# A change to a kernel

A Trainium2 kernel in raw Bass. Each change is traced through the code before it is run; then its result is given, and at the end why.

## The inputs

From the reference program:

~~~python
kernel_name = 'mk_prb_d1_jaxref_r4_186c12'
_drawn_inputs = setup_inputs
def setup_inputs(seed: int=0):
    np.random.seed(seed)
    _w = jnp.asarray
    def _L0_attn_setup():
        import jax, jax.numpy as jnp
        import numpy as np
        B, N, DIM, H = (2, 512, 256, 16)
        DH = DIM // H
        SCALE = DH ** (-0.5)
        def _rotary_emb(n, d, dtype):
            inv_freq = 1.0 / 10000.0 ** (jnp.arange(0, d, 2, dtype=jnp.float32) / d)
            freqs = jnp.outer(jnp.arange(n, dtype=jnp.float32), inv_freq)
            return jnp.concatenate([freqs, freqs], axis=-1).astype(dtype)
        def _rotate_half(x):
            x1, x2 = jnp.split(x, 2, axis=-1)
            return jnp.concatenate([-x2, x1], axis=-1)
        def _apply_rotary(freqs, t):
            return t * jnp.cos(freqs) + _rotate_half(t) * jnp.sin(freqs)
        key = jax.random.key(seed)
        ks = jax.random.split(key, 4)
        x = jax.random.normal(ks[0], (B, N, DIM), dtype=jnp.float32)
        Wq = jax.random.normal(ks[1], (DIM, DIM), dtype=jnp.float32) * DIM ** (-0.5)
        Wkv = jax.random.normal(ks[2], (DIM, DIM), dtype=jnp.float32) * DIM ** (-0.5)
        Wout = jax.random.normal(ks[3], (DIM, DIM), dtype=jnp.float32) * DIM ** (-0.5)
        bout = jnp.zeros((DIM,), dtype=jnp.float32)
        return {'x': x, 'Wq': Wq, 'Wkv': Wkv, 'Wout': Wout, 'bout': bout}
    _L0_attn_in = _L0_attn_setup()
    def _L0_ffn_setup():
        import jax, jax.numpy as jnp
        import numpy as np
        DIM = 256
        HIDDEN = 768
        SCALE = 1.0 / 127.0
        def _dequant(w_int, dtype):
            return w_int.astype(dtype) * jnp.asarray(SCALE, dtype)
        key = jax.random.key(seed)
        k_x, k_g, k_u, k_d = jax.random.split(key, 4)
        x = jax.random.normal(k_x, (4, 512, DIM), dtype=jnp.float32)
        w_gate = jax.random.randint(k_g, (HIDDEN, DIM), -127, 128, dtype=jnp.int32)
        w_up = jax.random.randint(k_u, (HIDDEN, DIM), -127, 128, dtype=jnp.int32)
        w_down = jax.random.randint(k_d, (DIM, HIDDEN), -127, 128, dtype=jnp.int32)
        return {'x': x, 'w_gate': w_gate, 'w_up': w_up, 'w_down': w_down}
    _L0_ffn_in = _L0_ffn_setup()
    _d = {'L0_attn_x': _L0_attn_in['x'], 'L0_attn_Wq': _L0_attn_in['Wq'], 'L0_attn_Wkv': _L0_attn_in['Wkv'], 'L0_attn_Wout': _L0_attn_in['Wout'], 'L0_attn_bout': _L0_attn_in['bout'], 'L0_ffn_w_gate': _L0_ffn_in['w_gate'], 'L0_ffn_w_up': _L0_ffn_in['w_up'], 'L0_ffn_w_down': _L0_ffn_in['w_down']}
    _x0 = _d['L0_attn_x']
    _d['L0_attn_x'] = jax.random.normal(jax.random.fold_in(jax.random.key(seed), 1), (4, 1024, 256), dtype=_x0.dtype)
    del _x0
    return _d
def setup_inputs(seed=0):
    import zlib
    import numpy as np
    out = dict(_drawn_inputs(seed))
    spreads = {'L0_attn_bout': (0.0, 0.8)}
    factors = {'L0_attn_Wq': 8.0, 'L0_attn_Wkv': 8.0, 'L0_attn_Wout': 8.0}
    for name, (base, spread) in spreads.items():
        noise = np.random.default_rng([zlib.crc32(name.encode()), seed]).standard_normal(out[name].shape)
        drawn = base * np.exp(spread * noise) if base else spread * noise
        out[name] = jnp.asarray(drawn.astype(out[name].dtype))
    for name, factor in factors.items():
        out[name] = (out[name] * factor).astype(out[name].dtype)
    return out
~~~

## The kernel

This version passes the check below. Parts that the changes do not touch are left out, as marked.

~~~python
from contextlib import ExitStack
import numpy as np
import concourse.bass as bass
from concourse import mybir
ALU = mybir.AluOpType
ACT = mybir.ActivationFunctionType
AX = mybir.AxisListType
F32 = mybir.dt.float32
BF16 = mybir.dt.bfloat16
FP16 = mybir.dt.float16
I32 = mybir.dt.int32
P = 128
BATCH, SEQ, DIM = 4, 1024, 256
HEADS, DH = 16, 16
HIDDEN = 768
EPS = 1e-5
DEQUANT = 1.0 / 127.0
H_SCALE = 0.25
CHUNK = 512
CT = CHUNK // P
CPB = SEQ // CHUNK
BT = SEQ // P
NCHUNK = BATCH * CPB
KD = DIM // P
KH = HIDDEN // P
HG = HEADS * DH // P
HPG = P // DH
PAIRS = BATCH * HEADS // 2
PPB = HEADS // 2
RING = 4
STEPS = BT
NPART = 2
PROD = 3 * DH
MPARTS = 3
ROWS = PROD + MPARTS
HEAD_ROWS = 64
W_TOP = 4096.0
M_UNIT = (2.0 ** 15, 2.0 ** 5, 1.0)
MAXES = 2 * BT
LEAD = 13
INV_AT = 4
COPY_O_AT = 1
TILE_SLOT = 3
FIRST_SLOT = 2
FIRST = FIRST_SLOT * STEPS + 1
TURNS = PAIRS // RING - 1
LAG = 10
TILES_FROM = (LAG - FIRST_SLOT) // RING
LAST = FIRST_SLOT + TURNS * RING
CREDIT = 2
QH = SEQ // CHUNK
PER_STEP = 2 * QH
PBUF = 4
TILE_INDEX = 2 * (TILE_SLOT + 1)
WHOLE = None
VALUES = {PBUF + n: divmod(n, 2) for n in range(2 * STEPS)}
LAST_VALUES = {n: VALUES[n] for n in range(PBUF, 14)} | {14: (5, WHOLE), 15: (6, WHOLE), 16: (7, WHOLE)}
LOOP_TILES = PAIRS - LAG
BACK_ROWS = P - 2 * DH
LATE_AT = {6: 22, 11: 23}
FRONT_AT = {0: 2, 1: 3, 2: 4, 4: 5, 7: 6, 8: 7, 13: 0, 14: 1}
GATE_BANKS = (6, 0)
LEAD_BANK = 2
LEAD_FROM = CPB
UNITS = KH - 2
def build(nc, x, w_q, w_kv, w_out, b_out, w_gate, w_up, w_down, rope, ident, out):
    xt = x.rearrange("b (t p) d -> b p t d", p=P)
    out_t = out.rearrange("b (t p) d -> b p t d", p=P)
    parts_d = nc.dram_tensor("parts_d", [2, BATCH * HEADS, NPART * DH, SEQ], FP16).ap()
    o_d = nc.dram_tensor("o_d", [BATCH, HG, P, SEQ], F32).ap()
    o_heads = o_d.rearrange("b g (h d) (q n) -> (b g h) d q n", d=DH, q=QH)
    inv_d = nc.dram_tensor("inv_d", [BATCH * HEADS, SEQ], F32).ap()
    inv_groups = inv_d.rearrange("(b g h) n -> b g h n", g=HG, h=HPG)
    with ExitStack() as ctx:
        def sb(name, shape, dt):
            return ctx.enter_context(nc.sbuf_tensor(name, shape, dt))
        def sem(name):
            return ctx.enter_context(nc.semaphore(name))
# ... lines 79 to 106 left out
        arena = sb("arena", [P, 15 * 1024], F32)
        side = sb("side", [P, 5 * CHUNK + 3 * KH * CHUNK // 2 + KD * HIDDEN], F32)
        used = [0]
        def carve(words, dt, pattern=None, room=arena, **dims):
            a = room[:, used[0]:used[0] + words]
            used[0] += words
            if dt != F32:
                a = a.bitcast(dt)
            return a.rearrange(pattern, **dims) if pattern else a
        int_g = carve(KD * HIDDEN, I32, "p (k n) -> p k n", k=KD)
        int_u = carve(KD * HIDDEN, I32, "p (k n) -> p k n", k=KD)
        int_d = carve(KH * DIM, I32, "p (k n) -> p k n", k=KH)
        xn = carve(CT * DIM, F32, "p (t d) -> p t d", t=CT)
        after_ints = used[0]
        xnT = carve(KD * CHUNK, F32, "p (k n) -> p k n", k=KD)
        used[0] = 0
        qk_hi = carve(CT * DIM, FP16, "p (g t n) -> p g t n", g=4, t=CT)
        x_hi = carve(CT * DIM // 2, FP16, "p (k t n) -> p k t n", k=KD, t=CT)
        assert used[0] <= KD * HIDDEN
        used[0] = KD * HIDDEN
        qk_lo = carve(CT * DIM, FP16, "p (g t n) -> p g t n", g=4, t=CT)
        x_lo = carve(CT * DIM // 2, FP16, "p (k t n) -> p k t n", k=KD, t=CT)
        assert used[0] <= 2 * KD * HIDDEN
        used[0] = after_ints
# ... lines 131 to 180 left out
        ps = ctx.enter_context(nc.psum_tensor("ps", [P, 8, CHUNK], F32))
# ... lines 182 to 189 left out
        wud_ready = sem("wud_ready")
# ... lines 191 to 201 left out
        rope_read = sem("rope_read")
# ... lines 203 to 216 left out
        silu_done = sem("silu_done")
        hid_done = sem("hid_done")
        hh_done = sem("hh_done")
        hl_done = sem("hl_done")
        x_hi_done = sem("x_hi_done")
        x_lo_done = sem("x_lo_done")
        x_turned = sem("x_turned")
# ... lines 224 to 277 left out
        def bank_proj(t):
            return ps[:, t, :]
        def bank_gate(j):
            return ps[:, GATE_BANKS[j % 2], :]
        def bank_up(j):
            return ps[:, GATE_BANKS[j % 2] + 1, :]
        def bank_x(k):
            return ps[:, 4 + k, :]
        def bank_down(c, t):
            if c < NCHUNK - 1:
                return ps[:, 4 + t // 2, (t % 2) * DIM:(t % 2 + 1) * DIM]
            return ps[:, 4 + t, 0:DIM]
        def lead_units(c):
            n = max(c - LEAD_FROM, 0) * UNITS
            return range(n, n + UNITS if c + 1 < NCHUNK else 2 * LEAD) if c >= LEAD_FROM else range(0)
        def with_tile(p):
            return p >= LAG
        def pair_base(p):
            return PER_STEP * STEPS * p + max(p - LAG, 0)
        def place(p, kt, j):
            n = PER_STEP * kt + j
            return pair_base(p) + n + (n >= TILE_INDEX) * with_tile(p)
        def tile_place(p):
            return pair_base(p) + TILE_INDEX
        def score_bank(n):
            return 4 + n % 3
        @block.sync
        def _(sp):
            def store_chunk(b, s):
                c = b * CPB + s
                sp.wait_ge(qk_turned, 32 * (c + 1))
                for g in range(4):
                    for k in range(NPART):
                        dst = parts_d[g // HG, bass.ds((b * HG + g % HG) * HPG, HPG), k * DH:(k + 1) * DH,
                                      s * CHUNK:(s + 1) * CHUNK]
                        sp.dma_start(dst, parts[:, k, g, :]).then_inc(parts_stored[g], 16)
            def turn_qk(c):
                if c:
                    for g in range(4):
                        sp.wait_ge(parts_stored[g], 16 * NPART * c)
                sp.wait_ge(qk_hi_done, CT * (c + 1))
                sp.dma_start_transpose(parts[:, 0, :, :].rearrange("p g (t n) -> p (g t) n", t=CT),
                                       qk_hi.rearrange("p g t n -> p (g t n)")).then_inc(qk_turned, 16)
                sp.wait_ge(qk_lo_done, CT * (c + 1))
                sp.dma_start_transpose(parts[:, 1, :, :].rearrange("p g (t n) -> p (g t) n", t=CT),
                                       qk_lo.rearrange("p g t n -> p (g t n)")).then_inc(qk_turned, 16)
            def turn_x(c):
                if c >= 2:
                    sp.wait_ge(up_done, KH * (c - 1))
                sp.wait_ge(x_hi_done, c)
                sp.dma_start_transpose(xh[c % 2].rearrange("p k (t n) -> p (k t) n", t=CT),
                                       x_hi.rearrange("p k t n -> p (k t n)")).then_inc(x_turned, 16)
                sp.wait_ge(x_lo_done, c)
                sp.dma_start_transpose(xl[c % 2].rearrange("p k (t n) -> p (k t) n", t=CT),
                                       x_lo.rearrange("p k t n -> p (k t n)")).then_inc(x_turned, 16)
            def load_pair(p, ring):
                if p % PPB == 0:
                    for g in range(4):
                        sp.wait_ge(parts_stored[g], 16 * NPART * CPB * (p // PPB + 1))
                for a in range(2):
                    top = HEAD_ROWS * a
                    q = parts_d[0, bass.ds(2 * p + a, 1), :, :].rearrange("o r n -> (o r) n")
                    k = parts_d[1, bass.ds(2 * p + a, 1), :, :].rearrange("o r n -> (o r) n")
                    for tile, first, part in ((qs, 0, q[0:DH, :]), (qs, DH, q), (ks, 0, k), (ks, 2 * DH, k[0:DH, :])):
                        n = part.shape[0]
                        sp.dma_start(tile[ring][top + first:top + first + n, :], part).then_inc(stacks_in[ring], 16)
            def turn_rows(p, slot):
                sp.wait_ge(msplit_done, p + 1)
                if p >= 2:
                    sp.wait_ge(m_in[(slot - 2) % RING], 32 * ((p - 2) // RING + 1))
                sp.dma_start_transpose(mrows[slot % 2][:, :, :], mparts[slot % 2][:, :]).then_inc(mturned, 16)
            def load_mrows(p, slot):
                sp.wait_ge(mturned, 16 * (p + 1))
                n = MPARTS * BT
                for a in range(2):
                    top = HEAD_ROWS * a + PROD
                    sp.dma_start(qs[slot % RING][top:top + MPARTS, :], mrows[slot % 2][a * n:(a + 1) * n, 0, :]
                                 ).then_inc(m_in[slot % RING], 16)
            def store_o(p, slot):
                sp.wait_ge(o_copied, p + 1)
                sp.dma_start(sums[slot % 2], osb[slot % 2][DH:DH + 32 * (PER_STEP - 1) + 1:32, :]
                             ).then_inc(o_stored[slot % 2], 16)
                for j in range(PER_STEP):
                    half, a = j // 2, j % 2
                    sp.dma_start(o_heads[bass.ds(2 * p + a, 1), :, half, :].rearrange("o d n -> (o d) n"),
                                 osb[slot % 2][32 * j:32 * j + DH, :]).then_inc(o_stored[slot % 2], 16)
            def store_inv(p, slot):
                sp.wait_ge(inv_done, p + 1)
                for half in range(QH):
                    tok = slice(half * CHUNK, (half + 1) * CHUNK)
                    sp.dma_start(inv_d[bass.ds(2 * p, 2), tok], invs[slot % 2][half * HEAD_ROWS:(half + 1) * HEAD_ROWS, :]
                                 ).then_inc(inv_stored[slot % 2], 16)
            def load_tile(b, t, k):
                tok = bass.ds(t * P, P)
                sp.dma_start(otile[k], o_d[bass.ds(b, 1), :, :, tok].rearrange("o g p n -> p (o g) n")
                             ).then_inc(tile_in[k], 16)
                for g in range(HG):
                    src = inv_groups[bass.ds(b, 1), g, :, tok].rearrange("o h n -> (o h) n")
                    sp.dma_start(itile[k][:, g, :], src.unsqueeze(1).to_broadcast((HPG, DH, P))
                                 ).then_inc(tile_in[k], 16)
            def store_res(b, t, n, k):
                if isinstance(n, int) and n >= LOOP_TILES:
                    sp.wait_ge(late_done, n - LOOP_TILES + 1)
                else:
                    sp.wait_ge(res_done, n + 1)
                sp.dma_start(out_t[bass.ds(b, 1), :, bass.ds(t, 1), :].rearrange("o p t d -> p (o t d)"),
                             res[k]).then_inc(res_free[k], 16)
            def load_x(c):
                sp.dma_start(x_all[:, c * CT:(c + 1) * CT, :],
                             xt[c // CPB][:, c % CPB * CT:(c % CPB + 1) * CT, :]).then_inc(x_in[c], 16)
# ... lines 388 to 422 left out
            def load_last(g, landed):
                rows = P if g == 0 else BACK_ROWS
                for k in range(CPB):
                    tok = slice(k * CHUNK, (k + 1) * CHUNK)
                    sp.dma_start(olast[k][0:rows, g, :], o_d[BATCH - 1, g, 0:rows, tok]).then_inc(landed, 16)
                    src = inv_groups[BATCH - 1, g, 0:rows // DH, tok]
                    sp.dma_start(ilast[k][0:rows, g, :], src.unsqueeze(1).to_broadcast((rows // DH, DH, CHUNK))
                                 ).then_inc(landed, 16)
            def tile_of(n):
                return n // BT, n % BT, n, n % 2
            def load_next(p):
                n = p + 1 - LAG
                for q in (p - 3, p - 2):
                    sp.wait_ge(inv_stored[q % 2], 16 * QH * (q // 2 + 1))
                sp.wait_ge(divided, CREDIT + n - 1)
                load_tile(*tile_of(n)[0:2], n % 2)
# ... lines 439 to 484 left out
        def _(pe):
            def turn_first_x():
                pe.wait_ge(xn_ready, 1)
                for k in range(KD):
                    for t in range(CT):
                        mm = pe.transpose(bank_x(k)[:, t * P:(t + 1) * P], xn[:, t, k * P:(k + 1) * P], identf[:, :])
                        if k + t == 0:
                            mm.then_inc(wout_done, CREDIT)
                    mm.then_inc(xT_ready, 1)
            def project(c):
                if c:
                    pe.wait_ge(x_turned, 32 * c)
                else:
                    pe.wait_ge(xT_copied, 2 * KD)
                if c == 1:
                    pe.wait_ge(whi_done, 2)
                    pe.wait_ge(wlo_done, 2)
                for t in range(CT):
                    if c and t == 0:
                        pe.wait_ge(silu_done, KH * c)
                        pe.wait_ge(hid_done, KH * c)
                    if t == 2 and c > LEAD_FROM:
                        pe.wait_ge(max_done, UNITS * (c - LEAD_FROM))
                    tok = slice(t * P, (t + 1) * P)
                    for k in range(KD):
                        if c == 0:
                            mm = pe.matmul(bank_proj(t), xnT[:, k, tok], wqkv[:, k, :],
                                           start=(k == 0), stop=(k == KD - 1))
                        else:
                            hi, lo = xh[c % 2][:, k, tok], xl[c % 2][:, k, tok]
                            pe.matmul(bank_proj(t), hi, wqkv_hi[:, k, :], start=(k == 0), stop=False)
                            pe.matmul(bank_proj(t), hi, wqkv_lo[:, k, :], start=False, stop=False)
                            mm = pe.matmul(bank_proj(t), lo, wqkv_hi[:, k, :], start=False, stop=(k == KD - 1))
                    mm.then_inc(proj_done, 1)
            def gate_up(c, j):
                if c + j == 0:
                    pe.wait_ge(xl_ready, KD)
                    pe.wait_ge(wg_ready, 1)
                    pe.wait_ge(wud_ready, 1)
                elif j == 1:
                    pe.wait_ge(rope_read, CT * c + 2)
                elif j:
                    pe.wait_ge(silu_done, KH * c + j - 1)
                    pe.wait_ge(hid_done, KH * c + j - 1)
                for w, bank, done in ((wg, bank_gate(j), gate_done), (wu, bank_up(j), up_done)):
                    n = 0
                    for k in range(KD):
                        for xp in (xh[c % 2], xl[c % 2]):
                            mm = pe.matmul(bank, w[:, k, j * P:(j + 1) * P], xp[:, k, :],
                                           start=(n == 0), stop=(n == 2 * KD - 1))
                            n += 1
                    mm.then_inc(done, 1)
            def down(c, t):
                if t == 0:
                    pe.wait_ge(wud_ready, 2)
                    pe.wait_ge(hh_done, KH * (c + 1))
                    pe.wait_ge(hl_done, KH * (c + 1))
                    if c:
                        pe.wait_ge(y_done, CT * c)
                for n in range(2 * KH):
                    hp = (hh, hl)[n // KH]
                    mm = pe.matmul(bank_down(c, t), hp[:, n % KH, t * P:(t + 1) * P], wd[:, n % KH, :],
                                   start=(n == 0), stop=(n == 2 * KH - 1))
                mm.then_inc(down_done, 1)
            def down_most(c, t):
                if t == 0:
                    pe.wait_ge(hh_done, KH * (c + 1) - 1)
                    pe.wait_ge(hl_done, KH * (c + 1) - 1)
                    pe.wait_ge(y_done, CT * c)
                elif t == 2:
                    pe.wait_ge(silu_done, KH * c + 5)
                    pe.wait_ge(hid_done, KH * c + 5)
                for n in range(2 * (KH - 1)):
                    hp = (hh, hl)[n // (KH - 1)]
                    k = n % (KH - 1)
                    pe.matmul(bank_down(c, t), hp[:, k, t * P:(t + 1) * P], wd[:, k, :], start=(n == 0), stop=False)
            def down_rest(c, t):
                if t == 0:
                    pe.wait_ge(hh_done, KH * (c + 1))
                    pe.wait_ge(hl_done, KH * (c + 1))
                pe.matmul(bank_down(c, t), hh[:, KH - 1, t * P:(t + 1) * P], wd[:, KH - 1, :], start=False, stop=False)
                pe.matmul(bank_down(c, t), hl[:, KH - 1, t * P:(t + 1) * P], wd[:, KH - 1, :], start=False, stop=True
                          ).then_inc(down_done, 1)
            def lead(n):
                pl, kt, h = n // MAXES, n % MAXES // 2, n % 2
                if n % MAXES == 0:
                    pe.wait_ge(stacks_in[pl], 16 * 8)
                pe.wait_ge(max_done, n)
                for a in range(2):
                    top = HEAD_ROWS * a
                    mm = pe.matmul(ps[:, LEAD_BANK + a, :], qs[pl][top:top + PROD, kt * P:(kt + 1) * P],
                                   ks[pl][top:top + PROD, h * CHUNK:(h + 1) * CHUNK], start=True, stop=True)
                mm.then_inc(max_scores, 1)
# ... lines 578 to 582 left out
            pe.matmul(ps[:, 7, 0:2], onesf[:, :], wmax[:, :], start=True, stop=True).then_inc(wsum_done, 1)
            for c in range(NCHUNK):
                project(c)
                if c == 0:
                    pe.wait_ge(wsum_done, 2)
                else:
                    for t in range(CT):
                        down(c - 1, t)
# ... lines 591 to 593 left out
                for j in range(2, KH):
                    if units:
                        if j == 2:
                            pe.wait_ge(rope_read, CT * (c + 1))
                        lead(units[j - 2])
                    gate_up(c, j)
                for n in units[UNITS:]:
                    lead(n)
            def free(p, first, last):
                exps = 0
                for n in range(max(first, 0), last + 1):
                    q = p - (n < pair_base(p))
                    if with_tile(q) and n == tile_place(q):
                        pe.wait_ge(wout_copied, q - LAG + 1)
                    else:
                        k = n - pair_base(q)
                        k -= with_tile(q) and k > TILE_INDEX
                        exps = PER_STEP * STEPS * q + k + 1
                if exps:
                    pe.wait_ge(exp_done, exps)
            def scores(turn, ls, half):
                p = turn * RING + ls // STEPS
                ring = (ls // STEPS) % RING
                kt = ls % STEPS
                if isinstance(turn, int) and turn + ls == 0:
                    pe.wait_ge(y_done, CT * (NCHUNK - 1) + 2 + half)
                if kt == 0 and half == 0:
                    pe.wait_ge(m_in[ring], 32 * (turn + ls // (RING * STEPS) + 1))
                free(p, place(p, kt, 2 * half) - 3, place(p, kt, 2 * half + 1) - 3)
# ... lines 623 to 627 left out
            def values(p, pl, kt, part):
                if kt == 0:
                    pe.wait_ge(v_staged, p + 1)
                    if p:
                        pe.wait_ge(o_copied, p)
                    else:
                        pe.wait_ge(wo_sum, 2)
                if part in (WHOLE, 0):
# ... lines 636 to 644 left out
            def maxima(turn, m, h):
                pl, kt = m // STEPS, m % STEPS
                p, ring, k = turn * RING + pl, pl % RING, 2 * kt + h
                n = MAXES * p + k
                if k == 0:
                    pe.wait_ge(stacks_in[ring], 16 * 8 * (turn + pl // RING + 1))
                if not isinstance(n, int) or n >= 2:
                    pe.wait_ge(max_done, n - 1)
                for a in range(2):
                    top = HEAD_ROWS * a
                    mm = pe.matmul(ps[:, 2 * h + a, :], qs[ring][top:top + PROD, kt * P:(kt + 1) * P],
                                   ks[ring][top:top + PROD, h * CHUNK:(h + 1) * CHUNK], start=True, stop=True)
                mm.then_inc(max_scores, 1)
# ... lines 658 to 671 left out
            def last_out(t):
                return ps[:, t // 2, (t % 2) * DIM:(t % 2 + 1) * DIM]
            def project_front(t):
                if t == 0:
                    pe.wait_ge(late_done, (BATCH - 1) * BT - LOOP_TILES)
                pe.matmul(last_out(t), olast[t // CT][:, 0, t % CT * P:(t % CT + 1) * P], wo[:, 0, :],
                          start=(t % 2 == 0), stop=False)
            def project_back(t):
                pe.matmul(last_out(t), olast[t // CT][0:BACK_ROWS, 1, t % CT * P:(t % CT + 1) * P], wo[0:BACK_ROWS, 1, :],
                          start=False, stop=False)
            def step(turn, ls, last_turn=False):
# ... lines 683 to 686 left out
                for half in range(2):
# ... lines 688 to 697 left out
                    elif p == 0 and slot:
                        if slot == 1:
                            pe.wait_ge(identh_ready, 1)
                            pe.wait_ge(y_done, CT * NCHUNK)
                        for k in range(KD):
                            pe.matmul(ps[:, 7, :], identh[:, :], wg[:, k, 0:CHUNK], start=True, stop=True)
# ... lines 704 to 765 left out
        def _(act):
            def roots(a, b):
                act.wait_ge(var_done, b + 1)
                act.activation(std[:, a:b], mv[:, a:b, 1], ACT.Sqrt, bias=epsb[:, 0:1]).then_inc(std_done, 1)
            def normalise(c):
                act.wait_ge(shift_done, 1 if c == 0 else 2 if c == 1 else 3 if c < 5 else 4)
                if c == 1:
                    act.wait_ge(xT_ready, KD)
                elif c:
                    act.wait_ge(x_lo_done, c - 1)
                for t in range(CT):
                    n = c * CT + t
                    ins = act.activation(xn[:, t, :], x_all[:, n, :], ACT.Identity, scale=rstd[:, n:n + 1],
                                         bias=shift[:, n:n + 1])
                ins.then_inc(xn_ready, 1)
            def copy_first_x(k):
                act.wait_ge(xT_ready, k + 1)
                act.activation(xnT[:, k, :], bank_x(k), ACT.Copy).then_inc(xT_copied, 1)
                act.activation(xh[0][:, k, :], bank_x(k), ACT.Copy).then_inc(xT_copied, 1)
            def high_x(c):
                if c == 1:
                    act.wait_ge(wg_ready, 1)
                else:
                    act.wait_ge(x_turned, 32 * (c - 1))
                act.wait_ge(xn_ready, c + 1)
                act.activation(x_hi.rearrange("p k t n -> p t k n"), xn.rearrange("p t (k n) -> p t k n", k=KD), ACT.Copy
                               ).then_inc(x_hi_done, 1)
            def high_w():
                act.wait_ge(proj_done, CT)
                act.wait_ge(xl_ready, KD)
                act.wait_ge(wgain_done, 1)
                for o in range(2):
                    part = slice(o * DIM, (o + 1) * DIM)
                    act.activation(wqkv_hi[:, :, part], wqkv[:, :, part], ACT.Copy, scale=wgain[:, o:o + 1]
                                   ).then_inc(whi_done, 1)
            def second_scale():
                act.wait_ge(rope_read, CT)
                for o in range(2):
                    table = rope_sb[:, :, :, o, :]
                    act.activation(table, table, ACT.Copy, scale=wunit[:, o:o + 1]).then_inc(rope_scaled, 1)
            def silu(c, j):
                act.wait_ge(gate_done, KH * c + j + 1)
                act.wait_ge(hid_done, KH * c + max(j - 1, 0))
                act.activation(gact[j % 2][:, :], bank_gate(j), ACT.Silu, scale=DEQUANT).then_inc(silu_done, 1)
            def high(c, j):
                if j == 0:
                    act.wait_ge(down_done, CT * c)
                act.wait_ge(hid_done, KH * c + j + 1)
                act.activation(hh[:, j, :], hid[j % 3][:, :], ACT.Copy).then_inc(hh_done, 1)
            def high_qk(c):
                if c:
                    act.wait_ge(qk_turned, 32 * c)
                for t in range(CT):
                    act.wait_ge(rope_done, CT * c + t + 1)
                    act.activation(qk_hi[:, :, t, :], qk[:, t, :].rearrange("p (g n) -> p g n", g=4), ACT.Copy
                                   ).then_inc(qk_hi_done, 1)
# ... lines 822 to 858 left out
            act.activation(warm[:, :], epsb[:, :], ACT.Exp)
            act.wait_ge(qk_turned, 32 * NCHUNK)
            def exps(turn, ls):
                pl = ls // STEPS
# ... lines 863 to 865 left out
                for j in range(PER_STEP):
                    if j == 0 and s >= PBUF:
                        act.wait_ge(pv_done, s - PBUF + 1)
                    if j % 2 == 0:
                        act.wait_ge(scores_done, QH * s + j // 2 + 1)
                    act.activation(probs[PER_STEP * (kt % PBUF) + j], ps[:, score_bank(place(p, kt, j)), :], ACT.Exp
                                   ).then_inc(exp_done, 1)
                    if j == 2 + with_tile(p) and kt == COPY_O_AT and p:
                        copy_o(p - 1, pl - 1, turn)
                    if j + 1 == PER_STEP and kt == COPY_O_AT and with_tile(p):
                        copy_tile(p - LAG, (p - LAG) % 2, score_bank(tile_place(p)))
            def copy_o(p, slot, turn):
                act.wait_ge(pv_done, STEPS * (p + 1))
                if p >= 2:
                    act.wait_ge(o_stored[slot % 2], 16 * (PER_STEP + 1) * (turn * (RING // 2) + slot // 2))
                act.activation(osb[slot % 2], ps[:, 7, :], ACT.Copy).then_inc(o_copied, 1)
            def copy_tile(n, k, bank):
                act.wait_ge(wout_done, CREDIT + n + 1)
                if n == 0:
                    act.wait_ge(wo_gain_done, 1)
                if n >= 2:
                    act.wait_ge(res_free[k], 16 * ((n - k) // 2))
                act.activation(res[k], ps[:, bank, 0:DIM], ACT.Copy, scale=wo_unit[:, 0:1]).then_inc(wout_copied, 1)
# ... lines 889 to 897 left out
        def _(dve):
            dve.memset(epsb[:, :], EPS).then_inc(var_done, 1)
            def moments(first, n):
                for t in range(first, first + n):
                    if t % CT == 0:
                        dve.wait_ge(x_in[t // CT], 16)
                    dve.bn_stats(stats[:, t, :], x_all[:, t, :]).then_inc(stats_done, 1)
                    if t > first:
                        dve.wait_ge(stats_done, t)
                        dve.bn_aggr(mv[:, t - 1, :], stats[:, t - 1, :]).then_inc(var_done, 1)
                dve.wait_ge(stats_done, t + 1)
                dve.bn_aggr(mv[:, t, :], stats[:, t, :]).then_inc(var_done, 1)
            def inverse(k, a, b):
                dve.wait_ge(std_done, k + 1)
                dve.reciprocal(rstd[:, a:b], std[:, a:b]).then_inc(rstd_done, 1)
                dve.wait_ge(rstd_done, k + 1)
                dve.scalar_tensor_tensor(shift[:, a:b], mv[:, a:b, 0], -1.0, rstd[:, a:b], ALU.mult, ALU.mult
                                         ).then_inc(shift_done, 1)
            def rotate(c, t):
                dve.wait_ge(proj_done, CT * c + t + 1)
                dve.wait_ge(rope_scaled, 2 if c == 0 else 4)
                src = bank_proj(t).rearrange("p (o h d) -> p o h d", o=2, d=DH)
                a = rope_a[t % 2].rearrange("p (o h d) -> p o h d", o=2, d=DH)
# ... lines 921 to 924 left out
                dve.wait_ge(rope_done, CT * c + max(t - 1, 0))
                dve.tensor_tensor(a, src, cos, ALU.mult)
                dve.tensor_tensor(b[:, :, :, 0:half], src[:, :, :, half:DH], sin[:, :, :, 0:half], ALU.mult)
                dve.tensor_tensor(b[:, :, :, half:DH], src[:, :, :, 0:half], sin[:, :, :, half:DH], ALU.mult
                                  ).then_inc(rope_read, 1)
            def rotated(c, t):
                if t == 0:
                    dve.wait_ge(qk_hi_done, CT * c)
                    dve.wait_ge(qk_lo_done, CT * c)
                    dve.wait_ge(v_kept, c)
                dve.wait_ge(rope_read, CT * c + t + 1)
                dve.tensor_tensor(qk[:, t, :], rope_a[t % 2], rope_b[t % 2], ALU.add).then_inc(rope_done, 1)
            def low_first_x(k):
                dve.wait_ge(xT_copied, 2 * (k + 1))
                dve.tensor_tensor(xl[0][:, k, :], xnT[:, k, :], xh[0][:, k, :], ALU.subtract).then_inc(xl_ready, 1)
            def low_x(c):
                if c == 1:
                    dve.wait_ge(wud_ready, 1)
                else:
                    dve.wait_ge(x_turned, 32 * (c - 1))
                dve.wait_ge(x_hi_done, c)
                dve.tensor_tensor(x_lo.rearrange("p k t n -> p t k n"), xn.rearrange("p t (k n) -> p t k n", k=KD),
                                  x_hi.rearrange("p k t n -> p t k n"), ALU.subtract).then_inc(x_lo_done, 1)
            def low_w(o):
                if o == 0:
                    dve.wait_ge(proj_done, CT)
                    dve.wait_ge(xl_ready, KD)
                    dve.wait_ge(wgain_done, 1)
                part = slice(o * DIM, (o + 1) * DIM)
                dve.wait_ge(whi_done, o + 1)
                dve.scalar_tensor_tensor(wqkv_lo[:, :, part], wqkv[:, :, part], wgain[:, o:o + 1],
                                         wqkv_hi[:, :, part], ALU.mult, ALU.subtract).then_inc(wlo_done, 1)
            def gated(c, j):
                dve.wait_ge(silu_done, KH * c + j + 1)
                dve.wait_ge(up_done, KH * c + j + 1)
                dve.wait_ge(hh_done, KH * c + max(j - 2, 0))
                dve.wait_ge(hl_done, KH * c + max(j - 2, 0))
                dve.scalar_tensor_tensor(hid[j % 3][:, :], bank_up(j), DEQUANT * H_SCALE, gact[j % 2][:, :],
                                         ALU.mult, ALU.mult).then_inc(hid_done, 1)
            def add_ffn(c, t):
                dve.wait_ge(down_done, CT * c + (t // 2 * 2 + 2 if c < NCHUNK - 1 else t + 1))
                if t == 0:
                    dve.wait_ge(biased, CT * (c + 1))
                row = x_all[:, c * CT + t, :]
                dve.scalar_tensor_tensor(row, bank_down(c, t), DEQUANT / H_SCALE, row, ALU.mult, ALU.add
                                         ).then_inc(y_done, 1)
            def rope_chunk(c):
                for t in range(CT):
                    rotate(c, t)
                    if t >= 1:
                        rotated(c, t - 1)
                    if c in (1, 2) and t == 1:
                        inverse(c + 1, 2 * CT + 3 * CT * (c - 1), 2 * CT + 3 * CT * c)
                rotated(c, CT - 1)
            def balance():
                for o in range(2):
                    dve.tensor_reduce(wmax[:, o:o + 1], wqkv[:, :, o * DIM:(o + 1) * DIM], AX.XY, ALU.max,
                                      apply_absolute_value=True).then_inc(wmax_done, 1)
                dve.wait_ge(wsum_done, 1)
                dve.tensor_scalar(wsum[:, :], ps[:, 7, 0:2], 1e-30, None, ALU.max).then_inc(wsum_done, 1)
                dve.wait_ge(wsum_done, 2)
                dve.reciprocal(ratio[:, 0:1], wsum[:, 0:1]).then_inc(wsum_done, 1)
                dve.wait_ge(wsum_done, 3)
                dve.tensor_tensor(ratio[:, 1:2], ratio[:, 0:1], wsum[:, 1:2], ALU.mult).then_inc(ratio_done, 1)
            def scale_rope(by):
                for o in range(2):
                    table = rope_sb[:, :, :, o, :]
                    dve.tensor_scalar(table, table, by[:, o:o + 1], None, ALU.mult).then_inc(rope_scaled, 1)
            def first_scale():
                dve.tensor_scalar(wunit[:, :], wsum[:, :], 1.0 / W_TOP, None, ALU.mult).then_inc(wunit_done, 1)
                dve.wait_ge(wunit_done, 1)
                dve.reciprocal(wgain[:, :], wunit[:, :]).then_inc(wgain_done, 1)
                dve.wait_ge(root_done, 1)
                dve.reciprocal(scale[:, 1:2], scale[:, 0:1]).then_inc(scale_done, 1)
                dve.wait_ge(scale_done, 1)
                dve.wait_ge(rope_in, 16)
                scale_rope(scale)
            def maxima(turn, m, h, bank):
                pl, kt = m // STEPS, m % STEPS
                k = 2 * kt + h
                p = turn * RING + pl
                n = MAXES * p + k
                dve.wait_ge(max_scores, n + 1)
                dve.tensor_reduce(negmax[pl % 2][:, h, :, kt], ps[:, bank:bank + 2, :],
                                  AX.X, ALU.max, negate=True).then_inc(max_done, 1)
                if k + 1 == MAXES:
                    combine(p, pl)
            def combine(p, pl):
                if not (isinstance(p, int) and p < 2):
                    dve.wait_ge(msplit_done, p - 1)
                dve.wait_ge(max_done, MAXES * (p + 1))
                dve.tensor_tensor(rowmax[pl % 2][:, :, :], negmax[pl % 2][:, 0, :, :], negmax[pl % 2][:, 1, :, :],
                                  ALU.min).then_inc(rowmax_done, 1)
            moments(0, CT)
            inverse(0, 0, CT)
            moments(CT, CT)
            inverse(1, CT, 2 * CT)
            dve.wait_ge(ident_in, 16)
            dve.tensor_copy(identh[:, :], identf[:, :]).then_inc(identh_ready, 1)
            dve.wait_ge(wqkv_in, 32)
            balance()
            first_scale()
            for k in range(KD):
                low_first_x(k)
            dve.wait_ge(ints_in[0], 16)
            dve.tensor_copy(wg[:, :, :], int_g).then_inc(wg_ready, 1)
            for c in range(NCHUNK):
                rope_chunk(c)
                if c:
                    for t in range(CT):
                        add_ffn(c - 1, t)
                gated(c, 0)
                gated(c, 1)
                units = lead_units(c)
                for j in range(2, KH):
                    if c + 1 < NCHUNK and j == 2:
                        low_x(c + 1)
                    if units:
                        n = units[j - 2]
                        maxima(0, n // 2, n % 2, LEAD_BANK)
                    if c == 1:
                        moments(2 * CT + 3 * (CT + j - 2), 3)
                    gated(c, j)
                    if c == 0 and j in (3, 4):
                        low_w(j - 3)
                if c == 0:
                    moments(2 * CT, 3 * CT)
                for n in units[UNITS:]:
                    maxima(0, n // 2, n % 2, LEAD_BANK)
            for t in range(CT):
                add_ffn(NCHUNK - 1, t)
            dve.wait_ge(wo_scaled, 1)
            dve.tensor_reduce(wo_max[:, 0:1], wo[:, :, :], AX.XY, ALU.max, apply_absolute_value=True
                              ).then_inc(wo_max_done, 1)
            def wo_range():
                dve.wait_ge(wo_sum, 1)
                dve.tensor_scalar(wo_unit[:, 0:1], ps[:, 7, 0:1], 1e-30, 1.0 / W_TOP, ALU.max, ALU.mult
                                  ).then_inc(wo_sum, 1)
            def wo_gain():
                dve.wait_ge(wo_sum, 2)
                dve.reciprocal(wo_unit[:, 1:2], wo_unit[:, 0:1]).then_inc(wo_gain_done, 1)
            def invert(p, slot):
                dve.wait_ge(o_stored[slot % 2], 16 * (PER_STEP + 1) * pairs_before(p, slot))
                if not isinstance(p, int) or p >= 2:
                    dve.wait_ge(inv_stored[slot % 2], 16 * QH * (pairs_before(p, slot) - 1))
                dve.reciprocal(invs[slot % 2], sums[slot % 2]).then_inc(inv_done, 1)
            def pairs_before(p, slot):
                return (p - slot % 2) // 2 + 1
            def step(turn, ls, last_turn=False):
                m = ls + LEAD
                q = ls // STEPS
                if not last_turn or m < RING * STEPS:
                    maxima(turn, m, 0, 0)
                    if turn + ls == 1:
                        wo_range()
                    maxima(turn, m, 1, 2)
                    if turn + ls == 1:
                        wo_gain()
                if ls % STEPS == INV_AT and (q or not isinstance(turn, int)) and not (last_turn and q == RING - 1):
                    invert(turn * RING + q - 1, q - 1)
            for ls in range(FIRST):
# ... lines 1086 to 1091 left out
            def divide_last(g, landed, done):
                rows = P if g == 0 else BACK_ROWS
                dve.wait_ge(landed, 16 * 2 * CPB)
                for k in range(CPB):
                    dve.tensor_tensor(olast[k][0:rows, g, :], olast[k][0:rows, g, :], ilast[k][0:rows, g, :], ALU.mult
                                      ).then_inc(done, 1)
            def add_late(n):
                dve.wait_ge(wout_done, CREDIT + n + 1)
                dve.wait_ge(res_free[n % 2], 16 * (n // 2))
                dve.tensor_tensor(res[n % 2], ps[:, 0, 0:DIM], x_all[:, n, :], ALU.add).then_inc(late_done, 1)
# ... lines 1102 to 1115 left out
        def _(pool):
# ... lines 1117 to 1124 left out
            for i in range(2):
                ins = pool.memset(mparts[i][:, :], 0.0)
            ins.then_inc(divided, CREDIT)
            pool.wait_ge(divided, CREDIT)
            for w, of, i in ((wu, int_u, 1), (wd, int_d, 2)):
                pool.wait_ge(ints_in[i], 16)
                pool.tensor_copy(w[:, :, :], of).then_inc(wud_ready, 1)
            pool.wait_ge(bias_in, 16)
            def low_hid(c, j):
                pool.wait_ge(hh_done, KH * c + j + 1)
                if j == 0:
                    pool.wait_ge(down_done, CT * c)
                pool.tensor_tensor(hl[:, j, :], hid[j % 3][:, :], hh[:, j, :], ALU.subtract).then_inc(hl_done, 1)
            def low_qk(c, t):
                if c == 0 and t == 0:
                    pool.wait_ge(wud_ready, 2)
                elif t == 0:
                    pool.wait_ge(qk_turned, 32 * c)
                pool.wait_ge(qk_hi_done, CT * c + t + 1)
                pool.tensor_tensor(qk_lo[:, :, t, :], qk[:, t, :].rearrange("p (g n) -> p g n", g=4), qk_hi[:, :, t, :],
                                   ALU.subtract).then_inc(qk_lo_done, 1)
            def keep_values(c):
                pool.wait_ge(rope_done, CT * (c + 1))
                pool.tensor_copy(v_all[:, c * CT:(c + 1) * CT, :], qk[:, :, DIM:2 * DIM]).then_inc(v_kept, 1)
            def add_bias(c):
                pool.wait_ge(xn_ready, c + 1)
                for t in range(CT):
                    row = x_all[:, c * CT + t, :]
                    pool.tensor_tensor(row, row, bias[:, :], ALU.add).then_inc(biased, 1)
            def split_max(p, slot):
                pool.wait_ge(rowmax_done, p + 1)
                if not (isinstance(p, int) and p < 2):
                    pool.wait_ge(mturned, 16 * (p - 1))
                rm = rowmax[slot % 2][:, :, :]
                mp = mparts[slot % 2][:, 0:2 * MPARTS * BT].rearrange("p (a k i) -> p a k i", a=2, k=MPARTS)
                n = 5 * p
                pool.tensor_tensor(mp[:, :, 0, :], rm, munit[:, 0, :, :], ALU.mult).then_inc(msplit, 1)
                pool.wait_ge(msplit, n + 1)
                pool.tensor_tensor(mwhole[:, :, :], mp[:, :, 0, :], munit[:, 1, :, :], ALU.mult).then_inc(msplit, 1)
                pool.wait_ge(msplit, n + 2)
                pool.tensor_tensor(mrest[:, :, :], rm, mwhole[:, :, :], ALU.subtract).then_inc(msplit, 1)
                pool.wait_ge(msplit, n + 3)
                pool.tensor_tensor(mp[:, :, 1, :], mrest[:, :, :], munit[:, 2, :, :], ALU.mult).then_inc(msplit, 1)
                pool.wait_ge(msplit, n + 4)
                pool.tensor_tensor(mwhole[:, :, :], mp[:, :, 1, :], munit[:, 3, :, :], ALU.mult).then_inc(msplit, 1)
                pool.wait_ge(msplit, n + 5)
                pool.tensor_tensor(mp[:, :, 2, :], mrest[:, :, :], mwhole[:, :, :], ALU.subtract).then_inc(msplit_done, 1)
            for c in range(NCHUNK):
                add_bias(c)
                if c + 1 == NCHUNK:
                    split_max(0, 0)
                if c:
                    for t in range(CT):
                        low_qk(c, t)
                keep_values(c)
                for j in range(KH):
                    low_hid(c, j)
                    if c == 0 and 1 <= j <= CT:
                        low_qk(0, j - 1)
            def stage_values(p, batch, slot, pair):
                for a in range(2):
                    src = v_all[:, bass.ds(batch * BT, BT), bass.ds(pair * 2 * DH + a * DH, DH)]
                    ins = pool.tensor_copy(vstage[slot % 2][:, a, :, 0:DH], src)
                ins.then_inc(v_staged, 1)
            pool.wait_ge(y_done, CT * NCHUNK)
            for i in range(2):
                for a in range(2):
                    pool.memset(vstage[i][:, a, :, DH:2 * DH], 1.0).then_inc(ones_set, 1)
            pool.wait_ge(ones_set, 5)
            stage_values(0, 0, 0, 0)
            def divide(n, k):
                pool.wait_ge(tile_in[k], 16 * (1 + HG) * ((n - k) // 2 + 1))
                pool.wait_ge(wout_done, CREDIT + n - 1)
                div = pool.tensor_tensor(atile[k], otile[k], itile[k], ALU.mult)
                if n >= LOOP_TILES:
                    div.then_inc(divided, 1)
                    return
                div.then_inc(quotient, 1)
                pool.wait_ge(quotient, 2 * n + 1)
                pool.tensor_copy(atile_hi[k], atile[k]).then_inc(quotient, 1)
                pool.wait_ge(quotient, 2 * n + 2)
                pool.tensor_tensor(atile_lo[k], atile[k], atile_hi[k], ALU.subtract).then_inc(divided, 1)
            def split_wo():
                pool.wait_ge(wo_gain_done, 1)
                gain = wo_unit[:, 1:2].unsqueeze(2).to_broadcast((P, HG, DIM))
                pool.tensor_tensor(whole, wo[:, :, :], gain, ALU.mult).then_inc(wo_split, 1)
                pool.wait_ge(wo_split, 1)
                pool.tensor_copy(wo_hi[:, :, :], whole).then_inc(wo_split, 1)
                pool.wait_ge(wo_split, 2)
                pool.tensor_tensor(wo_lo[:, :, :], whole, wo_hi[:, :, :], ALU.subtract).then_inc(wo_split, 1)
            def add_tile(n, k, row):
                pool.wait_ge(wout_copied, n + 1)
                pool.tensor_tensor(res[k], res[k], x_all[:, bass.ds(row, 1), :].rearrange("p o d -> p (o d)"), ALU.add
                                   ).then_inc(res_done, 1)
            def slot(turn, j, tiles):
# ... lines 1220 to 1225 left out
                p = turn * RING + q
                if isinstance(p, int) and p >= PAIRS:
                    return
                split_max(p, q)
# ... lines 1230 to 1246 left out
def rotary_tables():
    inv = np.float32(1.0) / np.power(10000.0, np.arange(0, DH, 2) / DH).astype(np.float32)
    angle = np.outer(np.arange(SEQ, dtype=np.float32), inv).astype(np.float32)
    angle = np.concatenate([angle, angle], axis=-1)
    sign = np.where(np.arange(DH) < DH // 2, -1.0, 1.0).astype(np.float32)
    cos, sin = np.cos(angle), np.sin(angle) * sign
    scale = np.array([DH ** -0.5, 1.0], np.float32)
    both = np.stack([cos, sin], 1)[:, :, None, :] * scale[None, None, :, None]
    both = both.reshape(BT, P, 2, 2, DH).transpose(1, 0, 2, 3, 4)
    return np.ascontiguousarray(both.astype(np.float32))
def kernel(L0_attn_x, L0_attn_Wq, L0_attn_Wkv, L0_attn_Wout, L0_attn_bout,
# ... lines 1258 to 1274 left out
    for name, a in laid_out.items():
        a = np.ascontiguousarray(a)
        arrays[f"{name}_dram"] = a
        args.append(nc.dram_tensor(f"{name}_dram", a.shape, mybir.dt.from_np(a.dtype), kind="ExternalInput").ap())
    args.append(nc.dram_tensor("out_dram", (BATCH, SEQ, DIM), F32, kind="ExternalOutput").ap())
# ... lines 1280 to 1283 left out
~~~

## The check

Each version is built for the chip and then run in the instruction-level simulator with its race detector on. The run must end, and the outputs must be finite and agree with the reference within bounds. A version can fail by a data race, a semaphore race, a deadlock, NaN or inf, wrong values, a read of memory that it has not written, or a refusal by the build. The simulator fills memory that was never written with NaN and refuses most reads of bytes that still belong to an earlier tile.

## Change 1, to the kernel above

~~~diff
--- before.py
+++ after.py
@@ -59,7 +59,7 @@
 BACK_ROWS = P - 2 * DH
 LATE_AT = {6: 22, 11: 23}
 FRONT_AT = {0: 2, 1: 3, 2: 4, 4: 5, 7: 6, 8: 7, 13: 0, 14: 1}
-GATE_BANKS = (6, 0)
+GATE_BANKS = (0, 6)
 LEAD_BANK = 2
 LEAD_FROM = CPB
 UNITS = KH - 2
@@ -501,8 +501,8 @@
                     pe.wait_ge(wlo_done, 2)
                 for t in range(CT):
                     if c and t == 0:
-                        pe.wait_ge(silu_done, KH * c)
-                        pe.wait_ge(hid_done, KH * c)
+                        pe.wait_ge(silu_done, KH * c - 1)
+                        pe.wait_ge(hid_done, KH * c - 1)
                     if t == 2 and c > LEAD_FROM:
                         pe.wait_ge(max_done, UNITS * (c - LEAD_FROM))
                     tok = slice(t * P, (t + 1) * P)
@@ -521,9 +521,12 @@
                     pe.wait_ge(xl_ready, KD)
                     pe.wait_ge(wg_ready, 1)
                     pe.wait_ge(wud_ready, 1)
+                if j == 0:
+                    pe.wait_ge(rope_read, CT * c + 2)
                 elif j == 1:
-                    pe.wait_ge(rope_read, CT * c + 2)
-                elif j:
+                    pe.wait_ge(silu_done, KH * c)
+                    pe.wait_ge(hid_done, KH * c)
+                else:
                     pe.wait_ge(silu_done, KH * c + j - 1)
                     pe.wait_ge(hid_done, KH * c + j - 1)
                 for w, bank, done in ((wg, bank_gate(j), gate_done), (wu, bank_up(j), up_done)):
@@ -552,8 +555,8 @@
                     pe.wait_ge(hl_done, KH * (c + 1) - 1)
                     pe.wait_ge(y_done, CT * c)
                 elif t == 2:
-                    pe.wait_ge(silu_done, KH * c + 5)
-                    pe.wait_ge(hid_done, KH * c + 5)
+                    pe.wait_ge(silu_done, KH * (c + 1))
+                    pe.wait_ge(hid_done, KH * (c + 1))
                 for n in range(2 * (KH - 1)):
                     hp = (hh, hl)[n // (KH - 1)]
                     k = n % (KH - 1)
@@ -937,14 +940,6 @@
             def low_first_x(k):
                 dve.wait_ge(xT_copied, 2 * (k + 1))
                 dve.tensor_tensor(xl[0][:, k, :], xnT[:, k, :], xh[0][:, k, :], ALU.subtract).then_inc(xl_ready, 1)
-            def low_x(c):
-                if c == 1:
-                    dve.wait_ge(wud_ready, 1)
-                else:
-                    dve.wait_ge(x_turned, 32 * (c - 1))
-                dve.wait_ge(x_hi_done, c)
-                dve.tensor_tensor(x_lo.rearrange("p k t n -> p t k n"), xn.rearrange("p t (k n) -> p t k n", k=KD),
-                                  x_hi.rearrange("p k t n -> p t k n"), ALU.subtract).then_inc(x_lo_done, 1)
             def low_w(o):
                 if o == 0:
                     dve.wait_ge(proj_done, CT)
@@ -1034,17 +1029,17 @@
                     for t in range(CT):
                         add_ffn(c - 1, t)
                 gated(c, 0)
+                if c == 1:
+                    moments(5 * CT, 2)
                 gated(c, 1)
                 units = lead_units(c)
                 for j in range(2, KH):
-                    if c + 1 < NCHUNK and j == 2:
-                        low_x(c + 1)
                     if units:
                         n = units[j - 2]
                         maxima(0, n // 2, n % 2, LEAD_BANK)
+                    gated(c, j)
                     if c == 1:
-                        moments(2 * CT + 3 * (CT + j - 2), 3)
-                    gated(c, j)
+                        moments(5 * CT + 2 * (j - 1), 4 if j + 1 == KH else 2)
                     if c == 0 and j in (3, 4):
                         low_w(j - 3)
                 if c == 0:
@@ -1143,6 +1138,13 @@
                 pool.wait_ge(qk_hi_done, CT * c + t + 1)
                 pool.tensor_tensor(qk_lo[:, :, t, :], qk[:, t, :].rearrange("p (g n) -> p g n", g=4), qk_hi[:, :, t, :],
                                    ALU.subtract).then_inc(qk_lo_done, 1)
+            def low_x(c):
+                if c >= 2:
+                    pool.wait_ge(x_turned, 32 * (c - 1))
+                pool.wait_ge(x_hi_done, c)
+                for k in range(KD):
+                    ins = pool.tensor_tensor(x_lo[:, k, :, :], xn[:, :, k * P:(k + 1) * P], x_hi[:, k, :, :], ALU.subtract)
+                ins.then_inc(x_lo_done, 1)
             def keep_values(c):
                 pool.wait_ge(rope_done, CT * (c + 1))
                 pool.tensor_copy(v_all[:, c * CT:(c + 1) * CT, :], qk[:, :, DIM:2 * DIM]).then_inc(v_kept, 1)
@@ -1177,6 +1179,8 @@
                     for t in range(CT):
                         low_qk(c, t)
                 keep_values(c)
+                if c + 1 < NCHUNK:
+                    low_x(c + 1)
                 for j in range(KH):
                     low_hid(c, j)
                     if c == 0 and 1 <= j <= CT:
~~~

### Trace

1. Hunks in order.
- `GATE_BANKS` (6, 0) → (0, 6): even j uses PSUM banks 0/1 (gate/up), odd j banks 6/7.
- `project`: `silu_done`/`hid_done` waits at t == 0 drop to `KH*c - 1`.
- `gate_up`: j == 0 waits `rope_read >= CT*c + 2`; j == 1 waits silu/hid `>= KH*c`; j ≥ 2 unchanged.
- `down_most` t == 2: waits rise from `KH*c + 5` to `KH*(c+1)`; banks 6, 7.
- DVE `low_x` removed, with its waits on `wud_ready`, `x_turned`, `x_hi_done`.
- DVE loop: `moments` calls at c == 1 redistributed; `stats_done`, `var_done`.
- Pool `low_x` added: writes `x_lo`, reads `xn`, `x_hi`, increments `x_lo_done`.
- Pool loop: `low_x(c + 1)` after `keep_values(c)`.

Constants: KH = 6, CT = 4, KD = 2, NCHUNK = 8, UNITS = 4.

2. Banks 0/1 at `project(c)`. Are the previous readers finished? Banks 0/1 now serve j = 0, 2, 4. The last readers are `silu(c-1, 4)` and `gated(c-1, 4)`, which bring their semaphores to 6(c-1)+5 = 6c−1. For c = 1 that is 5, for c = 4 it is 23, for c = 7 it is 41, and the wait is `KH * c - 1`. Banks 2/3 stay under the unchanged `max_done` wait at t == 2. Closed by the new count.

3. `gate_up(c, 0)` writes banks 0/1, read by `rotate(c, 0)` and `rotate(c, 1)`. `rope_read` rises once per `rotate`, on its third op, so `4c + 2` (2, 18, 30) follows both. The first two ops of each `rotate` carry no increment and precede the third on the DVE queue, which the Trainium skill, "PSUM — Partial Sum Buffer", calls strict FIFO. The same wait guarded these banks when j = 1 owned them. With `elif` turned into `if`, c = 0, j = 0 takes all four waits; `rope_chunk(0)` needs `proj_done`, `rope_scaled` and `wg_ready`'s copy ahead of it on DVE, none of which follows `gate_up`. No cycle.

4. `gate_up(c, 1)` writes banks 6/7. Last readers are j = 5 of chunk c−1, counts 6c, matched by `KH * c`. For j ≥ 2 the bank pair was last read at j−2, count 6c + j − 1, as the wait has it. At c = 0, j = 1 the waits are trivially met; bank 7 was read by `dve.tensor_scalar(wsum, ps[:, 7, 0:2], ...)`, and `pe.wait_ge(wsum_done, 2)` after `project(0)` closes that.

5. Last chunk, c = 7. `bank_down(7, t)` is bank 4 + t, so t = 2, 3 land on banks 6/7, now read by `silu(7, 5)` and `gated(7, 5)`: count 48 = `KH * (c + 1)`. Closed if `gate_up(7, 5)` is issued before `down_most(7, 2)`. The printed loop issues all `gate_up(c, j)` and the trailing `lead(n)` inside the chunk loop and contains no `down_most` call in its printed part; the call site and lines 591 to 593 are left out. On DVE, `gated(7, 5)` precedes the trailing `maxima` and `add_ffn(7, t)` and needs nothing from `down_most`.

6. The reverse side: who next writes banks 0/1 after chunk 7? Before the change their last FFN readers were j = 5 (count 48), now j = 4 (count 47), which is earlier. PE `maxima` writes them after `max_done >= n - 1` = 25; trailing DVE maxima units 24 and 25 come after `gated(7, 5)`. Units for c = 7 are `range(20, 26)`, so units 20..23 precede `gated(7, 2..5)` and count 25 is unit 24, after `gated(7, 5)`, which itself waited `silu_done >= 48`. Ordered. Bank 7's later writers wait on `y_done` or `wo_sum`, after `add_ffn(7, ·)`.

7. `moments` coverage at c = 1. Calls: (20, 2); j = 2: (22, 2); j = 3: (24, 2); j = 4: (26, 2); j = 5: (28, 4). Tiles 20..31, as before, in order, so `stats_done` equals t + 1 after tile t and `var_done` ends at 33. `x_in` waits fire at t = 20, 24, 28. The ACT `roots` calls wait `var_done >= b + 1` and their positions are left out. `inverse(2, 8, 20)` sits in `rope_chunk(1)`, `inverse(3, 20, 32)` in `rope_chunk(2)`. The last `bn_aggr` now follows `gated(1, 5)` instead of preceding it. Could ACT block on `roots(20, 32)` before work that `gated(1, 5)` needs? Previously tile 31 already came after `gated(1, 4)`, so `roots` followed `silu(1, 4)`. `gated(1, 5)` needs `silu(1, 5)` and `high(1, 2)`. A `roots` between `silu(1, 4)` and `silu(1, 5)` would deadlock; the printed lines do not show that placement.

8. Pool `low_x` operands. `x_lo[:, k]` is [P, 4, 128] FP16, `xn[:, :, kP:(k+1)P]` [P, 4, 128] F32, all SBUF, the same mix as `low_qk`. `xn` visibility: `x_hi_done >= c` comes from `high_x(c)`, which waited `xn_ready >= c + 1`. The next `normalise`, that of chunk c + 1, waits `x_lo_done >= c`. The increment sits on k = 1 only; "GPSIMD Engine Reference" has each core handle its own 16 partitions in FIFO order and complete when all eight have drained, and both ops keep to their own partitions.

9. The dropped `wud_ready >= 1` wait for c = 1. `x_lo` occupies arena words 2560..3071, inside `int_u` (1536..3071), read by `pool.tensor_copy(wu, int_u)`. Now both are on Pool, and the only Pool wait on `wud_ready` is in `low_qk(0, 0)`, which comes after `low_x(1)`. Is there another chain? `low_x(1)` waits `x_hi_done >= 1`; `keep_values(0)` waits `rope_done >= 4`. DVE's `rope_chunk(0)` never waits on `wud_ready`. PE waits on it in `gate_up(0, 0)`; `high_x(1)` inherits that only if ACT issues `silu(0, 0)` first, and that order is left out. What remains is write-after-read on one queue: the `wd` copy, four `add_bias` ops and `keep_values` lie between, and the read and the write use identical partitions, hence the same core in FIFO order. The kernel's other reuses of this room do wait explicitly (`pool.wait_ge(wud_ready, 2)` in `low_qk`, which also covers only Pool-read bytes of `int_u`: `qk_lo` is words 1536..2559). That line marks a same-engine write over `int_u` as one that was given a semaphore. The Trainium skill does not say how a race detector treats a same-engine write-after-read. Elsewhere, `rotate` waits `rope_done` before rewriting `rope_a` read by DVE itself, the same pattern.

10. Deadlock through Pool. `low_x(c+1)` now precedes `low_hid(c, 0..5)`, so `high_x(c+1)` must not depend on `hl_done` of chunk c. `gated(c, j)` needs `hl_done >= 6c + j − 2`, first binding at j = 3. Previously DVE ran `low_x(c+1)` before `gated(c, 2)`, so `high_x(c+1)` already needed at most `gated(c, 1)`, which needs only `hl_done >= 6c`. `x_turned >= 32c` was needed by `project(c)` already. At c = 0, `low_qk(0, ·)` now follows `low_x(1)`; `high_x(1)` by the same bound needed no `low_qk`, provided ACT's waits there are the printed ones. No cycle found.

11. Weighing. Every PSUM wait matches the swapped banks, the `moments` counts agree, and no cycle appears in the printed lines. The riskiest new access is Pool's write of `x_lo` at c = 1 over `int_u`. No printed wait on `wud_ready` stands before it; it is held by Pool's per-core FIFO order on identical partitions and by `pool.wait_ge(x_hi_done, c)`, which may carry PE's `wud_ready` wait through `silu(0, 0)`. Since `high_x(1)` formerly had to come only before `gated(0, 2)`, either ACT order is possible. A data race there ranks first among faults, a deadlock at `roots` or `down_most` second; neither is certain. The forecast is a narrow pass.

Verdict before the run: it passes the check (chance of passing: 57 in 100).

### Result

The version failed with a data race.

~~~text
RaceCondition: Single-core race (core 0)
WRITE(arena) without proper synchronization with prior op READ(arena) which is Pool instruction #16, but this WRITE is only synchronized with Pool instructions through #15.
Prior Instruction I-12557 :  PL TensorCopy wait:S[ints_in1]>=16 out=[dt.float16@side_set+1536:[[17408, 128], [1, 1536]]] in=[dt.int32@arena_set+1536:[[15360, 128], [1, 1536]]]  update:S[wud_ready]++1
Current Instruction I-12569 :  PL TensorTensor wait:S[x_hi_done]>=1 out=[dt.float16@arena_set+5120:[[30720, 128], [1, 512]]] in=[dt.float32@arena_set+4608:[[15360, 128], [256, 4], [1, 128]], dt.float16@arena_set+2048:[[30720, 128], [1, 512]]] op=AluOpType.subtract 
~~~

## Trying a fix

Step 9 names this write: `low_x(1)` on `x_lo`, arena words 2560..3071, over `int_u`, read by the `wu` copy, Pool instruction #16. Pool is synchronized only through #15. The move dropped `wud_ready >= 1`; restoring it on Pool covers #16, while `x_turned` covers later chunks.

~~~diff
--- before.py
+++ after.py
@@ -1142,4 +1142,6 @@
                 if c >= 2:
                     pool.wait_ge(x_turned, 32 * (c - 1))
+                else:
+                    pool.wait_ge(wud_ready, 1)
                 pool.wait_ge(x_hi_done, c)
                 for k in range(KD):
~~~

The `wu` copy is the first of the two increments of `wud_ready`, so count 1 covers its read of `int_u` before either `x_lo` write. The `wd` copy's increment follows in Pool order and does not disturb the wait. No cycle arises, since both copies precede `low_x(1)` in program order. The remaining risk is a later fault hidden by this one, such as the order of `roots` or `down_most` in left-out lines. A pass is likely. Chance of passing: 84 in 100.

The patched version passed the check.

The run confirms that the restored wait removes the race and that no later fault stopped the check; the patched version was not run on a chip. It cures the fault with one wait, at c = 1, on the earlier of the two weight copies, so it does not wait for the `wd` copy. `low_x` stays on Pool and the bank swap is kept. The placements of `roots` and `down_most` caused no deadlock in the simulator.

## Why change 1 failed

Queue order on Pool does not, for the race detector, order a write after a read; a wait that reaches the completion of the reader or of a later Pool compute instruction, directly or through another engine, or an explicit drain is required. The first half shows in the message, which counts the Pool instructions that such waits cover and stops at #15. Before the change the write ran on DVE, behind its own wait and after `gated(0, 1)`.

The Trainium skill, "GPSIMD Engine Reference", has each core finish its share before its next instruction, and the read and the write cover the same 128 partitions, so likely only the checker objects (not run on a chip).

The trace in hindsight. Step 9 found the pair with correct addresses, then rested on "the same core in FIFO order" and left the question open. Step 11 went wrong: it called the write "held by Pool's per-core FIFO order" and by a wait that "may carry PE's `wud_ready` wait". It assumed unchecked that the detector accepts queue order, and it leaned on an unseen ACT order.

Step 9 had already quoted the contrary evidence: `pool.wait_ge(wud_ready, 2)` in `low_qk` makes Pool wait on its own copies before writing `qk_lo` over `int_u`. `act.wait_ge(wg_ready, 1)` in `high_x` would be redundant after `silu(0, 0)`, which hints that the chain was absent. The message agrees: the write waits for `x_hi_done` and is still synchronized only through #15.

Of the deciding steps on the bank swap, 2 and 4 hold on recount. The patched version differs from the failing one only in `low_x` and its run ended, so the deadlocks that step 11 feared at `roots` and `down_most` did not occur in the simulator.

To carry over. When an instruction moves to the engine that last read the bytes it overwrites and its wait is dropped, look for a printed wait on that reader's semaphore ahead of the new position. If there is none, and no other wait reaches that reader's completion, directly or through another engine, and no explicit drain stands between the two, expect the race detector to object where both are compute instructions, as here, and the write is not in place. A same-engine wait at a neighbouring write over the same room is a hint, not a condition.
